# A change to a kernel

A Trainium2 kernel in raw Bass. Each change is traced through the code before it is run; then its result is given, and at the end why.

## The inputs

From the reference program:

~~~python
kernel_name = 'mk_conv_seq_d2_conv_nchw64_b81aa8'
~~~

The reference program's inputs, by name, type and shape:

~~~text
x: float32 [16, 64, 192, 192]
L0_conv_Ws: float32 [9, 64]
L0_conv_bs: float32 [9]
L0_conv_W1: float32 [12, 64]
L0_conv_b1: float32 [12]
L0_conv_W2: float32 [576, 12]
L0_conv_b2: float32 [576]
L0_conv_std_ch: float32 [576]
L0_conv_Wc: float32 [64, 64, 3, 3]
L0_conv_bc: float32 [64]
L1_conv_sw1: float32 [9, 64]
L1_conv_sb1: float32 [9]
L1_conv_sstd1: float32 [9]
L1_conv_cw1_1: float32 [12, 64]
L1_conv_cb1_1: float32 [12]
L1_conv_cw2_1: float32 [576, 12]
L1_conv_cb2_1: float32 [576]
L1_conv_cstd1: float32 [576]
L1_conv_sw2: float32 [9, 64]
L1_conv_sb2: float32 [9]
L1_conv_sstd2: float32 [9]
L1_conv_cw1_2: float32 [12, 64]
L1_conv_cb1_2: float32 [12]
L1_conv_cw2_2: float32 [576, 12]
L1_conv_cb2_2: float32 [576]
L1_conv_cstd2: float32 [576]
~~~

## The kernel

This version passes the check below. Parts that the changes do not touch are left out, as marked.

~~~python
from contextlib import ExitStack
import numpy as np
import concourse.bass as bass
from concourse import mybir
F32 = mybir.dt.float32
BF16 = mybir.dt.bfloat16
ALU = mybir.AluOpType
ACT = mybir.ActivationFunctionType
AX_X = mybir.AxisListType.X
ds = bass.ds
IMAGES, C, H, W = 16, 64, 192, 192
TAPS, MID = 9, 12
P = 128
HALVES = 2
HROWS = H // HALVES
PITCH = W + 1
IMG = (HROWS + 2) * PITCH + 2
ROWS = 4
TILE = ROWS * W
TILES = HROWS // ROWS
CHUNK = TILE // 2
PPITCH = 256
PARTS = 3
FILTERS = PARTS * HALVES * TAPS
DDFS = 3
PER_IMAGE = DDFS * TILES
PIECE = 2 * ROWS
PIECES = HROWS // PIECE
QUARTERS = 4
BORDERS = 4
SLOPE = 0.1
EPS = 1e-10
TINY = 2.0 ** -63
STD_SPATIAL = 1.4142135623730951 / 3
CF_STEPS = 5
PRIMED = 2
RESIDUAL = "residual"
ADDED = ((1, 2, 3, 4, 5, 6, 7), (1, 3, 4, 6, 7), (RESIDUAL, 1, 3, 4, 6, 7))
SLOTS = ({1: 2, 2: 3, 3: 4, 4: 5, 5: 6, 6: 7, 7: 8}, {1: 2, 3: 3, 4: 4, 6: 2, 7: 3, 5: 7, 8: 8})
TAP2_SLOTS = (5, 6)
ADDS = tuple(len(a) for a in ADDED)
SHARED = TILES - 2
PAIRS = H // 2
HPAIRS = PAIRS // 2
BLOCKS = 6
CONV_GROUPS = TILES
STORES = CONV_GROUPS + 1
HOME = STORES * 2 * 16
MEAN_PARTS = PIECES + 2 * CONV_GROUPS + 1
def ddf_stack_kernel(nc, x, wspatial_in, bspatial_in, w1_in, b1_in, w2_in, tabs_in, wconv_in, bconv_in,
                     ident_in, wvar_in, wcopy_in, masks_in, out):
    ctx = ExitStack()
    nc.disable_value_cache = True
    with ctx:
        def sb(name, shape, dt=F32):
            return ctx.enter_context(nc.sbuf_tensor(name, shape, dt))
        def pb(name, shape):
            return ctx.enter_context(nc.psum_tensor(name, shape, F32))
        def sem(name):
            return ctx.enter_context(nc.semaphore(name))
        img_a = sb("img_a", [P, IMG])
        img_b = sb("img_b", [P, IMG])
        prod = sb("prod", [P, 9, TILE])
        wcopy_f32 = prod[:, 0:2, :].rearrange("p a n -> p (a n)")[:, 0:TAPS * P]
        result = sb("result", [P, 2, TILE])
        conv_pairs = sb("conv_pairs", [P, HALVES, CHUNK])
        conv_rows = sb("conv_rows", [P, TILE])
        squares = sb("squares", [P, CHUNK])
        rstd = sb("rstd", [P, CHUNK])
        high = sb("high", [P, CHUNK], BF16)
        middle = sb("middle", [P, CHUNK], BF16)
        filters = sb("filters", [P, 2, CHUNK], BF16)
        wfilt = sb("wfilt", [P, DDFS, 2, P])
        wvar = sb("wvar", [P, P])
        ident = sb("ident", [P, P])
        wcopy = sb("wcopy", [P, TAPS, P], BF16)
        wconv = sb("wconv", [P, BLOCKS, P])
        bconv = sb("bconv", [P, 1])
        w1 = sb("w1", [P, DDFS, 32])
        b1 = sb("b1", [32 * DDFS, 1])
        w2 = sb("w2", [32 * DDFS, TAPS, C])
        tabs = sb("tabs", [P, 3, DDFS, TAPS])
        masks = sb("masks", [P, 4])
        wspatial = sb("wspatial", [P, DDFS, TAPS])
        wmean = sb("wmean", [P, DDFS])
        bspatial = sb("bspatial", [1, DDFS, TAPS])
        bmean = sb("bmean", [1, DDFS])
        brow = prod[0:1, 8, 0:DDFS * P].rearrange("p (d m) -> p d m", d=DDFS)
        bcol = sb("bcol", [P, DDFS])
        sums = sb("sums", [P, TILES])
        mean_parts = sb("mean_parts", [P, MEAN_PARTS])
        x_sums = mean_parts[:, 0:PIECES]
        pooled = sb("pooled", [P, 1])
        hidden = sb("hidden", [32 * DDFS, 1])
        cf_raw = sb("cf_raw", [P, TAPS])
        w2_mean = prod[0:32 * DDFS, 7, 0:C]
        b2_mean = sb("b2_mean", [P, DDFS])
        cf_sq = sb("cf_sq", [P, TAPS])
        cf_var = sb("cf_var", [P, 1])
        cf_std = sb("cf_std", [P, 1])
        cf_inv = sb("cf_inv", [P, 1])
        cf = sb("cf", [P, TAPS])
        spread = [pb(f"spread{i}", [P, ROWS * PPITCH]) for i in range(2)]
        acc = pb("acc", [P, ROWS * PPITCH])
        p_filt = pb("p_filt", [P, 512])
        p_var = pb("p_var", [P, 512])
        normed = p_var[:, 0:CHUNK]
        rest = normed
        p_hidden = spread[1][:, 0:1]
        p_cf = spread[1][:, 2 * PPITCH:2 * PPITCH + TAPS]
        consts_in = sem("consts_in")
        zeroed = sem("zeroed")
        prep = sem("prep")
        channel_prep = sem("channel_prep")
        bias_rows = sem("bias_rows")
        bias_psum = sem("bias_psum")
        weights_ready = sem("weights_ready")
        x_first = [sem(f"x_first{i}") for i in range(QUARTERS)]
        x_in = sem("x_in")
        x_summed = sem("x_summed")
        edge_zeroed = sem("edge_zeroed")
        paired = [sem(f"paired{i}") for i in range(2)]
        halo_a = sem("halo_a")
        halo_b = sem("halo_b")
        filt_ready = sem("filt_ready")
        squares_ready = sem("squares_ready")
        var_ready = sem("var_ready")
        inv_step = sem("inv_step")
        normed_ready = sem("normed_ready")
        high_ready = sem("high_ready")
        rest_ready = sem("rest_ready")
        middle_ready = sem("middle_ready")
        split_ready = sem("split_ready")
        spread_ready = sem("spread_ready")
        product_ready = sem("product_ready")
# ... lines 136 to 152 left out
        def added(im, ddf, i=0):
            return im * (TILES * sum(ADDS)) + (TILES * sum(ADDS[:ddf]) + PRIMED) + i * ADDS[ddf]
        def rows(img, r, count, dv):
            return img[:, ds(r * PITCH + dv, count * PITCH)].rearrange("p (r w) -> p r w", w=PITCH)[:, :, 0:W]
        def psum_rows(t, r=0, count=ROWS):
            return t[:, r * PPITCH:(r + count) * PPITCH].rearrange("p (r w) -> p r w", w=PPITCH)[:, :, 0:W]
        def flat(t):
            return t.rearrange("p (r w) -> p r w", w=W)
        def zero_borders(eng, img):
            last = (HROWS + 1) * PITCH
            for part in (img[:, 0:last + PITCH].rearrange("p (r w) -> p r w", w=PITCH)[:, :, 0:1],
                         img[:, last + PITCH:IMG], img[:, 1:PITCH], img[:, last + 1:last + PITCH]):
                eng.memset(part, 0.0).then_inc(zeroed, 1)
        def half_groups(k):
            return 2 * ({0: CONV_GROUPS - 2, CONV_GROUPS - 1: CONV_GROUPS - 1}.get(k, k - 1) if isinstance(k, int)
                        else k - 1)
        def stores(k):
            return {0: CONV_GROUPS - 2, CONV_GROUPS - 1: STORES - 1}.get(k, k - 1) if isinstance(k, int) else k - 1
        def started(i, first):
            return not isinstance(i, int) or i >= first
        def tiles(eng, step, peeled=2, opened=False):
            if not opened:
                step(0, 0, 0, edge=True)
            step(1, 0, 1, edge=True)
            if peeled == 4:
                step(2, 1, 0)
                step(3, 1, 1)
            for pair in range(peeled // 2, TILES // 2 - 1):
                step(2 * pair, pair, 0)
                step(2 * pair + 1, pair, 1)
            step(TILES - 2, TILES // 2 - 1, 0)
            step(TILES - 1, TILES // 2 - 1, 1, last=True)
# ... lines 185 to 187 left out
        def _(sp):
# ... lines 189 to 195 left out
            def load(image, start, count, signal):
                for half in range(HALVES):
                    above = 1 if isinstance(start, int) and start == 0 and half == 1 else 0
                    below = 1 if isinstance(start, int) and start + count == HROWS and half == 0 else 0
                    n = count + above + below
                    dst = img_a[half * C:(half + 1) * C, ds((start + 1 - above) * PITCH + 1, n * PITCH)]
                    sp.dma_start(dst.rearrange("p (r w) -> p r w", w=PITCH)[:, :, 0:W],
                                 x[ds(image, 1), :, ds(half * HROWS + start - above, n), :]
                                 .rearrange("b c r w -> (b c) r w")).then_inc(signal, 16)
            def image_body(im, more):
                base = im * PER_IMAGE
                def pair_rows(i, par):
                    sp.wait_ge(tile_done, base + i + 1 + PRIMED)
                    for half in range(HALVES):
                        tile = flat(result[half * C:(half + 1) * C, par, :])
                        for low in range(2):
                            slot = 2 * i + half * HPAIRS + low
                            dst = img_b[(1 - low) * C:(2 - low) * C, ds(slot * PITCH + 1, 2 * PITCH)]
                            sp.dma_start(dst.rearrange("p (r w) -> p r w", w=PITCH)[:, :, 0:W],
                                         tile[:, low::2, :]).then_inc(paired[par], 16)
                def unpair(k, half):
                    sp.wait_ge(conv_staged, im * (2 * CONV_GROUPS) + half_groups(k) + half + 1 + PRIMED)
                    for odd in range(2):
                        dst = flat(conv_rows[half * C:(half + 1) * C, :])[:, odd::2, :]
                        sp.dma_start(dst, flat(conv_pairs[odd * C:(odd + 1) * C, half, :]))\
                          .then_inc(conv_home[half], 16)
                def unpair_group_0():
                    for part in range(2):
                        sp.wait_ge(conv_staged, im * (2 * CONV_GROUPS) + half_groups(0) + part + 1 + PRIMED)
                        for half in range(HALVES):
                            for odd in range(2):
                                row = (2 if part == half else 0) + odd
                                sp.dma_start(conv_rows[half * C:(half + 1) * C, row * W:(row + 1) * W],
                                             conv_pairs[odd * C:(odd + 1) * C, part, half * W:(half + 1) * W])\
                                  .then_inc(conv_home[part], 16)
                def ddf1_step(i, pair, par, edge=False, last=False):
                    if started(i, 1):
                        pair_rows(i - 1, 1 - par)
                    if started(i, 3):
                        unpair(i - 2, 0)
                        unpair(i - 2, 1)
# ... lines 237 to 252 left out
                def store(i, par):
                    sp.wait_ge(tile_done, base + 2 * TILES + i + 1 + PRIMED)
                    for half in range(HALVES):
                        dst = out[ds(im, 1), :, ds(i * ROWS + half * HROWS, ROWS), :]
                        sp.dma_start(dst.rearrange("b c r w -> (b c) (r w)"),
                                     result[half * C:(half + 1) * C, par, :]).then_inc(stored[par], 16)
                def turn(piece):
                    if started(piece, 1):
                        store(2 * piece - 2, 0)
                        store(2 * piece - 1, 1)
                    if more:
                        sp.wait_ge(sum_step, added(im, 2, 2 * piece + 1) + 1)
                        if not isinstance(piece, int) or piece < SHARED // 2:
                            sp.wait_ge(residual_added, im * SHARED + 2 * piece + 2 + PRIMED)
                        sp.wait_ge(x_in, (im * PIECES + piece) * (HALVES * 16) + PRIMED)
                        load(im + 1, piece * PIECE, PIECE, x_in)
                turn(0)
                for piece in range(1, PIECES - 1):
                    turn(piece)
                turn(PIECES - 1)
                store(TILES - 2, 0)
                store(TILES - 1, 1)
# ... lines 275 to 283 left out
        def _(pool):
            zero_borders(nc.gpsimd, img_a)
            pool.wait_ge(weights_ready, 1)
            with pool.Fori(0, IMAGES) as im:
                for ddf in range(DDFS):
                    base = im * PER_IMAGE + ddf * TILES
                    def step(i, par, last=False, ddf=ddf, base=base):
                        total = prod[:, par, :]
                        for k, tap in enumerate(ADDED[ddf]):
                            if tap == RESIDUAL:
                                pool.wait_ge(product_ready, (base + i) * TAPS + 1 + PRIMED)
                                count = ROWS if last else ROWS // 2
                                nc.gpsimd.tensor_tensor(out=flat(total[:, 0:count * W]),
                                                        in0=flat(total[:, 0:count * W]),
                                                        in1=rows(img_a, i * ROWS + 1, count, 1),
                                                        op=ALU.add).then_inc(sum_step, 1)
                                continue
                            pool.wait_ge(product_ready, (base + i) * TAPS + tap + 1 + PRIMED)
                            if k:
                                pool.wait_ge(sum_step, added(im, ddf, i) + k)
                            nc.gpsimd.tensor_tensor(out=total, in0=total, in1=prod[:, SLOTS[ddf > 0][tap], :],
                                                    op=ALU.add).then_inc(sum_step, 1)
                    for pair in range(SHARED // 2):
                        step(2 * pair, 0)
                        step(2 * pair + 1, 1)
                    step(SHARED, 0, last=True)
                    step(SHARED + 1, 1, last=True)
        @block.scalar
        def _(act):
            nc.scalar.preload_act_table_set("natural_log_exp_and_others")
            act.wait_ge(weights_ready, 1)
            def invert(m, ddf):
                act.wait_ge(filt_ready, m + 1)
                nc.scalar.activation(squares[:], p_filt[:, 0:CHUNK], ACT.Square,
                                     bias=bcol[:, ddf:ddf + 1]).then_inc(squares_ready, 1)
                act.wait_ge(var_ready, m + 1)
                act.wait_ge(normed_ready, m + PRIMED)
                nc.scalar.activation(rstd[:], p_var[:, 0:CHUNK], ACT.Ln, bias=masks[:, 3:4]).then_inc(inv_step, 1)
                act.wait_ge(inv_step, 4 * m + 1)
                nc.scalar.activation(rstd[:], rstd[:], ACT.Exp, scale=0.5).then_inc(inv_step, 1)
                act.wait_ge(inv_step, 4 * m + 2)
                nc.scalar.activation(rstd[:], rstd[:], ACT.Ln, bias=masks[:, 2:3]).then_inc(inv_step, 1)
                act.wait_ge(inv_step, 4 * m + 3)
                nc.scalar.activation(rstd[:], rstd[:], ACT.Exp, scale=-1.0).then_inc(inv_step, 1)
            def round_parts(m):
                act.wait_ge(normed_ready, m + 1 + PRIMED)
                nc.scalar.activation(high[:], normed, ACT.Copy).then_inc(high_ready, 1)
                act.wait_ge(rest_ready, m + 1)
                nc.scalar.activation(middle[:], rest, ACT.Copy).then_inc(middle_ready, 1)
            def sum_x(piece):
                v = img_a[:, ds((piece * PIECE + 1) * PITCH + 1, PIECE * PITCH)]
                nc.scalar.activation(v, v, ACT.Copy, accum_out=x_sums[:, ds(piece, 1)]).then_inc(x_summed, 1)
            def channel_filters(im, ddf, meanwhile=lambda: None):
                q = slice(32 * ddf, 32 * ddf + 32)
                act.wait_ge(hidden_psum, im * DDFS + ddf + 1)
                nc.scalar.activation(hidden[q, :], p_hidden[q, :], ACT.Relu, bias=b1[q, :],
                                     scale=1.0 / (H * W)).then_inc(hidden_ready, 1)
                meanwhile()
                act.wait_ge(cf_step, (im * DDFS + ddf) * CF_STEPS + 2)
                nc.scalar.activation(cf_std[:], cf_var[:], ACT.Ln, bias=masks[:, 3:4],
                                     scale=1.0 / (TAPS - 1)).then_inc(cf_std_step, 1)
                act.wait_ge(cf_std_step, (im * DDFS + ddf) * 2 + 1)
                nc.scalar.activation(cf_std[:], cf_std[:], ACT.Exp, scale=0.5).then_inc(cf_std_step, 1)
            def stage(im, k, half):
                q = half_groups(k) + half
                act.wait_ge(conv_ready, im * (2 * CONV_GROUPS) + q + 1)
                if half == 0:
                    act.wait_ge(conv_stored, im * STORES + stores(k) + PRIMED)
                nc.scalar.activation(flat(conv_pairs[:, half, :]), psum_rows(acc, 2 * half, 2), ACT.Copy,
                                     accum_out=mean_parts[:, ds(PIECES + q, 1)]).then_inc(conv_staged, 1)
            def open_image(im, meanwhile=lambda: None):
                channel_filters(im, 0)
                invert(im * PER_IMAGE + 1, 0)
                meanwhile()
                round_parts(im * PER_IMAGE + 1)
            def image_body(im, more):
                for ddf in range(DDFS):
                    base = im * PER_IMAGE + ddf * TILES
# ... lines 362 to 367 left out
                    def finish(i, pair, par, ddf=ddf, base=base):
                        if ddf == 2:
                            act.wait_ge(stored[par], (im * (TILES // 2) + pair) * (HALVES * 16) + PRIMED)
                        act.wait_ge(acc_ready, im * (2 * TILES) + (ddf - 1) * TILES + i + 1)
                        if ddf == 1:
                            nc.scalar.activation(rows(img_b, i * ROWS + 1, ROWS, 1), psum_rows(acc), ACT.Relu,
                                                 accum_out=sums[:, ds(i, 1)]).then_inc(tile_done, 1)
                        else:
                            nc.scalar.activation(flat(result[:, par, :]), psum_rows(acc),
                                                 ACT.Copy).then_inc(tile_done, 1)
                    def step(i, pair, par, edge=False, last=False, ddf=ddf, base=base, finish=finish):
                        if ddf and not edge:
                            finish(i - 2, pair - 1, par)
                        follows = (ddf if not last else (None, 2, 0 if more else None)[ddf])
                        if follows is not None:
                            invert(base + i + 1, follows)
                        if ddf == 0 and started(i, 3):
                            stage(im, i - 2, 0)
                        if follows is not None:
                            round_parts(base + i + 1)
                        if ddf == 2 and more and par == 1 and started(i, 3):
                            act.wait_ge(x_in, (im * PIECES + pair) * (HALVES * 16) + PRIMED)
                            sum_x(pair - 1)
                        if ddf == 0 and started(i, 3):
                            stage(im, i - 2, 1)
                        if ddf == 2 and more and last:
                            act.wait_ge(x_in, (im + 1) * (PIECES * HALVES * 16) + PRIMED)
                            sum_x(PIECES - 1)
                    tiles(act, step, 2 if ddf else 4, opened=(ddf == 0))
                    if ddf == 0:
                        for k in (CONV_GROUPS - 2, 0):
                            for half in range(HALVES):
                                stage(im, k, half)
                        stage(im, CONV_GROUPS - 1, 0)
                    else:
                        finish(TILES - 2, TILES // 2 - 1, 0)
                        if ddf == 2 and more:
                            open_image(im + 1, lambda finish=finish: finish(TILES - 1, TILES // 2 - 1, 1))
                        else:
                            finish(TILES - 1, TILES // 2 - 1, 1)
            for piece in range(PIECES):
                if piece % (PIECES // QUARTERS) == 0:
                    act.wait_ge(x_first[piece * QUARTERS // PIECES], HALVES * 16)
                sum_x(piece)
            invert(0, 0)
# ... lines 413 to 418 left out
        def _(dve):
# ... lines 420 to 422 left out
            dve.wait_ge(consts_in, 12 * 16)
            nc.vector.tensor_reduce(wmean[:], wspatial[:], AX_X, ALU.add).then_inc(prep, 1)
            nc.vector.tensor_reduce(bmean[:], bspatial[:], AX_X, ALU.add).then_inc(prep, 1)
            dve.wait_ge(prep, 4)
            nc.vector.tensor_scalar(wmean[:], wmean[:], -1.0 / TAPS, None, ALU.mult).then_inc(prep, 1)
            nc.vector.tensor_scalar(bmean[:], bmean[:], -1.0 / TAPS, None, ALU.mult).then_inc(prep, 1)
            dve.wait_ge(prep, 6)
            for d in range(DDFS):
                nc.vector.tensor_scalar(wspatial[:, d, :], wspatial[:, d, :], wmean[:, d:d + 1], None,
                                        ALU.add).then_inc(prep, 1)
                nc.vector.tensor_scalar(bspatial[:, d, :], bspatial[:, d, :], bmean[:, d:d + 1], None,
                                        ALU.add).then_inc(prep, 1)
            dve.wait_ge(prep, 6 + 2 * DDFS)
            for d in range(DDFS):
# ... lines 437 to 445 left out
            nc.vector.tensor_copy(wcopy[:].rearrange("p a n -> p (a n)"), wcopy_f32).then_inc(prep, 1)
            nc.vector.tensor_tensor(out=tabs[:, 1], in0=tabs[:, 1], in1=tabs[:, 2], op=ALU.mult).then_inc(prep, 1)
            dve.wait_ge(bias_psum, 1)
            nc.vector.tensor_copy(bcol[:], p_filt[:, 0:DDFS]).then_inc(prep, 1)
            nc.vector.tensor_reduce(w2_mean, w2[:].rearrange("q t c -> q c t"), AX_X, ALU.add).then_inc(channel_prep, 1)
            nc.vector.tensor_reduce(b2_mean[:], tabs[:, 0], AX_X, ALU.add).then_inc(channel_prep, 1)
            dve.wait_ge(channel_prep, 2)
            nc.vector.tensor_scalar(w2_mean, w2_mean, -1.0 / TAPS, None, ALU.mult).then_inc(channel_prep, 1)
            nc.vector.tensor_scalar(b2_mean[:], b2_mean[:], -1.0 / TAPS, None, ALU.mult).then_inc(channel_prep, 1)
            dve.wait_ge(channel_prep, 4)
            for tap in range(TAPS):
                nc.vector.tensor_tensor(out=w2[:, tap, :], in0=w2[:, tap, :], in1=w2_mean,
                                        op=ALU.add).then_inc(channel_prep, 1)
            for d in range(DDFS):
                nc.vector.tensor_scalar(tabs[:, 0, d, :], tabs[:, 0, d, :], b2_mean[:, d:d + 1], None,
                                        ALU.add).then_inc(channel_prep, 1)
            dve.wait_ge(channel_prep, 4 + TAPS + DDFS)
            nc.vector.tensor_scalar(mean_parts[:, MEAN_PARTS - 1:], bconv[:], float(H * W // 2), None,
                                    ALU.mult).then_inc(prep, 1)
            dve.wait_ge(prep, 6 + 2 * DDFS + DDFS * 2 * PARTS * HALVES + 4)
            nc.vector.memset(sums[:], 0.0).then_inc(weights_ready, 1)
            dve.wait_ge(weights_ready, 1)
            def normalise(m, ddf):
                dve.wait_ge(inv_step, 4 * m + 4)
                nc.vector.scalar_tensor_tensor(out=normed, in0=p_filt[:, 0:CHUNK], scalar=bcol[:, ddf:ddf + 1],
                                               in1=rstd[:], op0=ALU.add, op1=ALU.mult).then_inc(normed_ready, 1)
            def take_high(m):
                dve.wait_ge(high_ready, m + 1)
                nc.vector.scalar_tensor_tensor(out=rest, in0=high[:], scalar=masks[:, 0:1], in1=normed,
                                               op0=ALU.mult, op1=ALU.add).then_inc(rest_ready, 1)
            def take_middle(m, par):
                dve.wait_ge(middle_ready, m + 1)
                nc.vector.scalar_tensor_tensor(out=filters[:, par, :], in0=middle[:], scalar=masks[:, 1:2],
                                               in1=rest, op0=ALU.mult, op1=ALU.add).then_inc(split_ready, 1)
            def mean(im, ddf):
                done, count = ((x_summed, im * PIECES + PIECES),
                               (conv_staged, (im + 1) * (2 * CONV_GROUPS) + PRIMED),
                               (tile_done, im * PER_IMAGE + 2 * TILES + PRIMED))[ddf]
                dve.wait_ge(done, count)
                nc.vector.tensor_reduce(pooled[:], (x_sums, mean_parts[:], sums[:])[ddf],
                                        AX_X, ALU.add).then_inc(pooled_ready, 1)
            def channel_filters(im, ddf):
                at = (im * DDFS + ddf) * CF_STEPS
                dve.wait_ge(cf_psum, im * DDFS + ddf + 1)
                nc.vector.tensor_tensor(out=cf_raw[:], in0=p_cf, in1=tabs[:, 0, ddf, :],
                                        op=ALU.add).then_inc(cf_step, 1)
                dve.wait_ge(cf_step, at + 1)
                nc.vector.scalar_tensor_tensor(out=cf_sq[:], in0=cf_raw[:], scalar=1.0, in1=cf_raw[:], op0=ALU.mult,
                                               op1=ALU.mult, accum_out=cf_var[:]).then_inc(cf_step, 1)
                dve.wait_ge(cf_std_step, (im * DDFS + ddf) * 2 + 2)
                nc.vector.tensor_scalar(cf_std[:], cf_std[:], EPS, None, ALU.add).then_inc(cf_step, 1)
                dve.wait_ge(cf_step, at + 3)
                nc.vector.reciprocal(cf_inv[:], cf_std[:]).then_inc(cf_step, 1)
                dve.wait_ge(cf_step, at + 4)
                nc.vector.scalar_tensor_tensor(out=cf[:], in0=cf_raw[:], scalar=cf_inv[:, 0:1],
                                               in1=tabs[:, 1, ddf, :], op0=ALU.mult,
                                               op1=ALU.mult).then_inc(cf_step, 1)
                dve.wait_ge(cf_step, at + 5)
            def image_body(im, more):
                def total(i, par):
                    dve.wait_ge(sum_step, added(im, 0, i) + ADDS[0])
                    nc.vector.tensor_tensor(out=result[:, par, :], in0=prod[:, par, :], in1=result[:, par, :],
                                            op=ALU.add).then_inc(total_ready, 1)
                def leaky(i, par):
                    dve.wait_ge(total_ready, im * TILES + i + 1)
                    nc.vector.scalar_tensor_tensor(out=result[:, par, :], in0=result[:, par, :],
                                                   scalar=SLOPE, in1=result[:, par, :], op0=ALU.mult,
                                                   op1=ALU.max).then_inc(tile_done, 1)
                def conv_store(k, r, at=0, count=ROWS):
                    homes = stores(k) + (2 if isinstance(k, int) and k == 0 else 1)
                    for half in range(HALVES):
                        dve.wait_ge(conv_home[half], im * HOME + homes * 32 + PRIMED)
                    nc.vector.scalar_tensor_tensor(out=rows(img_a, r + 1, count, 1),
                                                   in0=flat(conv_rows[:, at * W:(at + count) * W]),
                                                   scalar=bconv[:, 0:1], in1=rows(img_a, r + 1, count, 1),
                                                   op0=ALU.add, op1=ALU.add).then_inc(conv_stored, 1)
                for ddf in range(DDFS):
                    base = im * PER_IMAGE + ddf * TILES
                    if ddf == 0:
                        nc.vector.memset(img_b[C:P, PAIRS * PITCH + 1:PAIRS * PITCH + 1 + W], 0.0)\
                          .then_inc(edge_zeroed, 1)
                    else:
                        if ddf == 1:
                            normalise(base, ddf)
# ... lines 530 to 536 left out
                        dve.wait_ge((halo_a, halo_b)[ddf - 1], im * 32 + 32)
                    def step(i, pair, par, edge=False, last=False, ddf=ddf, base=base):
                        n = base + i
                        first = edge and par == 0
                        for tap in range(TAPS):
                            if tap == 0:
# ... lines 543 to 545 left out
                            elif tap == 8 and ddf == 0:
                                dst = result[:, par, :]
                            else:
                                dst = prod[:, SLOTS[ddf > 0][tap], :]
                            if ddf == 0 and 1 <= tap <= 7 and not first:
# ... lines 551 to 562 left out
                            nc.vector.scalar_tensor_tensor(
                                out=flat(dst), in0=rows(source[ddf], i * ROWS + tap // 3, ROWS, tap % 3),
                                scalar=cf[:, tap:tap + 1], in1=psum_rows(spread[(par + tap) % 2]),
                                op0=ALU.mult, op1=ALU.mult).then_inc(product_ready, 1)
                            if ddf == 2 and tap == 7 and not (isinstance(i, int) and i >= SHARED):
                                dve.wait_ge(product_ready, n * TAPS + 6 + PRIMED)
                                row = prod[:, SLOTS[1][5], (ROWS - 1) * W:]
                                nc.vector.tensor_tensor(out=flat(row), in0=flat(row),
                                                        in1=rows(img_a, i * ROWS + ROWS, 1, 1),
                                                        op=ALU.add).then_inc(row_added, 1)
                            if ddf == 0 and not first:
                                if tap == 1:
# ... lines 575 to 580 left out
                            if follows is not None:
# ... lines 582 to 585 left out
                                if tap == 6:
                                    take_middle(n + 1, 1 - par)
                    tiles(dve, step, 2 if ddf else 4)
                    if ddf == 0:
                        dve.wait_ge(product_ready, (base + TILES) * TAPS + PRIMED)
# ... lines 591 to 595 left out
                        conv_store(0, HROWS - 2, 2, 2)
                    if ddf == 2 and more:
                        mean(im + 1, 0)
                        channel_filters(im + 1, 0)
# ... lines 600 to 608 left out
        def _(pe):
            pe.wait_ge(bias_rows, DDFS * 2 * PARTS * HALVES)
            for d in range(DDFS):
                mm = nc.tensor.matmul(p_filt[:, d:d + 1], lhsT=brow[:, d, :], rhs=ident[0:1, 0:1], start=True, stop=True)
            mm.then_inc(bias_psum, 1)
            pe.wait_ge(weights_ready, 1)
            def filt(m, i, ddf):
                pe.wait_ge(normed_ready, m + PRIMED)
                for chunk in range(2):
                    q = slice(chunk * P // 2, (chunk + 1) * P // 2)
                    mm = nc.tensor.matmul(flat(p_filt[q, 0:CHUNK]), lhsT=wfilt[:, ddf, chunk, q],
                                          rhs=rows(source[ddf], i * ROWS + 2 * chunk + 1, 2, 1),
                                          start=True, stop=True)
                mm.then_inc(filt_ready, 1)
            def variance(m):
                pe.wait_ge(squares_ready, m + 1)
                nc.tensor.matmul(p_var[:, 0:CHUNK], lhsT=wvar[:], rhs=squares[:], start=True,
                                 stop=True).then_inc(var_ready, 1)
            def add(slot, chunk, start=False, stop=False):
                return nc.tensor.matmul(psum_rows(acc, 2 * chunk, 2), lhsT=ident[:],
                                        rhs=flat(prod[:, slot, chunk * CHUNK:(chunk + 1) * CHUNK]),
                                        start=start, stop=stop)
            def spread_filter(n, par, tap, first, ddf_of_all):
                first = first and tap < 2
                pe.wait_ge(product_ready, n * TAPS + (0 if first else tap - 1) + PRIMED)
                if first and tap == 1:
                    pe.wait_ge(cf_step, ddf_of_all * CF_STEPS + 1)
                for chunk in range(2):
                    c = slice(chunk * P // 2, (chunk + 1) * P // 2)
                    mm = nc.tensor.matmul(psum_rows(spread[(par + tap) % 2], 2 * chunk, 2),
                                          lhsT=wcopy[c, tap, :], rhs=flat(filters[c, par, :]),
                                          start=True, stop=True)
                mm.then_inc(spread_ready, 1)
            def open_image(im, meanwhile=lambda tap: None):
                channel_filters(im, 0)
                n = im * PER_IMAGE
                pe.wait_ge(split_ready, n + 1)
                for tap in range(TAPS):
                    spread_filter(n, 0, tap, True, im * DDFS)
                    if tap == 0:
                        filt(n + 1, 1, 0)
                    if tap == 2:
                        variance(n + 1)
                    meanwhile(tap)
                    if tap == TAPS - 1:
                        filt(n + 2, 2, 0)
            def channel_filters(im, ddf):
                q = slice(32 * ddf, 32 * ddf + 32)
                pe.wait_ge(pooled_ready, im * DDFS + ddf + 1)
                nc.tensor.matmul(p_hidden[q, :], lhsT=w1[:, ddf, :], rhs=pooled[:], start=True,
                                 stop=True).then_inc(hidden_psum, 1)
                pe.wait_ge(hidden_ready, im * DDFS + ddf + 1)
                for half in range(HALVES):
                    for tap in range(TAPS):
                        mm = nc.tensor.matmul(p_cf[half * C:(half + 1) * C, tap:tap + 1], lhsT=w2[q, tap, :],
                                              rhs=hidden[q, :], start=True, stop=True)
                mm.then_inc(cf_psum, 1)
            def convolve(slot, count, out_ap, blocks=range(BLOCKS)):
                for block in blocks:
                    mm = nc.tensor.matmul(out_ap, lhsT=wconv[:, block, :],
                                          rhs=rows(img_b, slot + block // 3, count, block % 3),
                                          start=(block == 0), stop=(block == BLOCKS - 1))
                return mm
            def image_body(im, more):
                def group(k, half, blocks=range(BLOCKS)):
                    if blocks[0] == 0:
                        pe.wait_ge(conv_staged, im * (2 * CONV_GROUPS) + half_groups(k) + half - 1 + PRIMED)
                    mm = convolve(2 * k - 1 + half * HPAIRS, 2, psum_rows(acc, 2 * half, 2), blocks)
                    if blocks[-1] == BLOCKS - 1:
                        mm.then_inc(conv_ready, 1)
                for ddf in range(DDFS):
# ... lines 680 to 682 left out
                    def accumulate(i, par, tap, ddf=ddf, base=base):
                        if tap == 1:
                            pe.wait_ge(tile_done, base + i + PRIMED)
                            add(SLOTS[1][5], 0, start=True)
                        if tap == 3:
                            if ddf == 2 and not (isinstance(i, int) and i >= SHARED):
                                pe.wait_ge(row_added, im * SHARED + i + 1)
                            add(SLOTS[1][5], 1, start=True)
                        if tap == 4:
                            add(SLOTS[1][8], 0)
                            add(SLOTS[1][8], 1)
                        if tap == 5:
                            add(TAP2_SLOTS[par], 0)
                            add(TAP2_SLOTS[par], 1)
                        if tap == 6:
                            if ddf == 2 and not (isinstance(i, int) and i >= SHARED):
                                nc.tensor.matmul(psum_rows(acc, 2, 1), lhsT=ident[:],
                                                 rhs=rows(img_a, i * ROWS + 3, 1, 1), start=False,
                                                 stop=False).then_inc(residual_added, 1)
                            pe.wait_ge(sum_step, added(im, ddf, i) + ADDS[ddf])
                            add(par, 0, stop=True)
                        if tap == 7:
                            add(par, 1, stop=True).then_inc(acc_ready, 1)
                    def step(i, pair, par, edge=False, last=False, ddf=ddf, base=base,
                             accumulate=accumulate, group=group):
                        n = base + i
                        first = edge and par == 0
                        last_but_one = isinstance(i, int) and i == TILES - 2
                        pe.wait_ge(split_ready, n + 1)
                        for tap in range(TAPS):
                            spread_filter(n, par, tap, edge and par == 0, im * DDFS + ddf)
                            follows = (ddf if not last else (None, 2, 0 if more else None)[ddf])
                            if follows is not None:
                                if tap == 0 and first:
                                    filt(n + 1, 0 if last else i + 1, follows)
                                if tap == 2:
                                    variance(n + 1)
                            after = (None if last else ddf if not last_but_one else (None, 2, 0 if more else None)[ddf])
                            if tap == TAPS - 1 and last_but_one and ddf == 2 and more:
                                pe.wait_ge(x_summed, (im + 1) * PIECES + 1)
                            if tap == TAPS - 1 and after is not None:
                                filt(n + 2, 0 if last_but_one else i + 2, after)
                            if ddf and not (edge and par == 0):
                                accumulate(i - 1, 1 - par, tap)
                            if ddf == 0 and 1 <= tap < 7 and started(i, 3):
                                half, blocks = ((0, (1, 2)), (0, (3,)), (0, (4, 5)),
                                                (1, (0, 1)), (1, (2, 3)), (1, (4, 5)))[tap - 1]
                                group(i - 2, half, blocks)
                            if ddf == 0 and tap == 7 and started(i, 2):
                                for p, count in ((par, pair), (1 - par, pair if par == 0 else pair + 1)):
                                    pe.wait_ge(paired[p], (im * (TILES // 2) + count) * (2 * HALVES * 16) + PRIMED)
                                group(i - 1, 0, (0,))
                            if ddf == 0 and tap == 8 and last:
                                group(i - 1, 0, (1, 2))
                    tiles(pe, step, 2 if ddf else 4, opened=(ddf == 0))
                    if ddf == 0:
                        group(CONV_GROUPS - 2, 0, (3, 4, 5))
                        group(CONV_GROUPS - 2, 1)
                        pe.wait_ge(paired[1], (im + 1) * (TILES // 2 * 2 * HALVES * 16) + PRIMED)
                        before = im * (2 * CONV_GROUPS) + half_groups(0) - 1
                        pe.wait_ge(conv_staged, before + PRIMED)
                        convolve(HPAIRS - 1, 2, psum_rows(acc, 0, 2)).then_inc(conv_ready, 1)
                        pe.wait_ge(conv_staged, before + 1 + PRIMED)
                        pe.wait_ge(edge_zeroed, im + 1)
                        convolve(0, 1, psum_rows(acc, 2, 1))
                        convolve(PAIRS - 1, 1, psum_rows(acc, 3, 1)).then_inc(conv_ready, 1)
                        group(CONV_GROUPS - 1, 0)
                        group(CONV_GROUPS - 1, 1, (0, 1, 2, 3))
                        pe.wait_ge(conv_stored, im * STORES + stores(CONV_GROUPS - 1) + PRIMED)
                        filt(base + TILES, 0, 1)
                        group(CONV_GROUPS - 1, 1, (4,))
                        variance(base + TILES)
                        group(CONV_GROUPS - 1, 1, (5,))
                    if ddf == 2 and more:
                        def last_sum(tap, accumulate=accumulate, base=base):
                            if tap == 1:
                                pe.wait_ge(product_ready, (base + TILES) * TAPS + PRIMED)
                            for turn in ((), (1, 3), (4,), (5,), (6,), (7,), (), (), ())[tap]:
                                accumulate(TILES - 1, 1, turn)
                        open_image(im + 1, last_sum)
                    elif ddf:
                        pe.wait_ge(product_ready, (base + TILES) * TAPS + PRIMED)
                        for tap in range(TAPS):
                            accumulate(TILES - 1, 1, tap)
            pe.wait_ge(x_summed, 1)
            filt(0, 0, 0)
            variance(0)
            open_image(0)
            with pe.Fori(0, IMAGES - 1) as im:
                image_body(im, True)
            image_body(IMAGES - 1, False)
def kernel(x, L0_conv_Ws, L0_conv_bs, L0_conv_W1, L0_conv_b1, L0_conv_W2, L0_conv_b2, L0_conv_std_ch,
# ... lines 775 to 819 left out
    masks = np.zeros((P, 4), f32)
# ... lines 821 to 836 left out
    args = [nc.dram_tensor(f"in_{k}", v.shape, mybir.dt.from_np(v.dtype), kind="ExternalInput").ap()
            for k, v in arrays.items()]
    res = nc.dram_tensor("result_dram", (IMAGES, C, H, W), F32, kind="ExternalOutput").ap()
# ... lines 840 to 843 left out
~~~

## The check

Each version is built for the chip and then run in the instruction-level simulator with its race detector on. The run must end, and the outputs must be finite and agree with the reference within bounds. A version can fail by a data race, a semaphore race, a deadlock, NaN or inf, wrong values, a read of memory that it has not written, or a refusal by the build. The simulator fills memory that was never written with NaN and refuses most reads of bytes that still belong to an earlier tile. The race detector takes semaphore waits and drains, with what follows from them, as order. Queue order serves between TensorE's matmuls and transposes, except in the row-tile case below; on another engine it does not order a compute instruction's write after an earlier compute instruction's read, whatever the distance. It also counts as data races, when nothing orders them, two engines on one PSUM bank and 32-partition quadrant, reads included; two matmuls from different row tiles of one tiling mode into one bank and quadrant; and two Pool instructions in which different Q7 cores both read or both write the same 16 partitions, the cores being counted from each operand's start partition. A wait on an engine's compute instruction covers its earlier compute instructions. Most reads of SBUF or PSUM bytes last written under another tensor's name are refused, padding included.

## Change 1, to the kernel above

~~~diff
--- before.py
+++ after.py
@@ -67,7 +67,9 @@
         conv_rows = sb("conv_rows", [P, TILE])
         squares = sb("squares", [P, CHUNK])
         rstd = sb("rstd", [P, CHUNK])
+        normed = sb("normed", [P, CHUNK])
         high = sb("high", [P, CHUNK], BF16)
+        rest = squares
         middle = sb("middle", [P, CHUNK], BF16)
         filters = sb("filters", [P, 2, CHUNK], BF16)
         wfilt = sb("wfilt", [P, DDFS, 2, P])
@@ -104,8 +106,6 @@
         acc = pb("acc", [P, ROWS * PPITCH])
         p_filt = pb("p_filt", [P, 512])
         p_var = pb("p_var", [P, 512])
-        normed = p_var[:, 0:CHUNK]
-        rest = normed
         p_hidden = spread[1][:, 0:1]
         p_cf = spread[1][:, 2 * PPITCH:2 * PPITCH + TAPS]
         consts_in = sem("consts_in")
@@ -327,9 +327,9 @@
                 nc.scalar.activation(rstd[:], rstd[:], ACT.Exp, scale=-1.0).then_inc(inv_step, 1)
             def round_parts(m):
                 act.wait_ge(normed_ready, m + 1 + PRIMED)
-                nc.scalar.activation(high[:], normed, ACT.Copy).then_inc(high_ready, 1)
+                nc.scalar.activation(high[:], normed[:], ACT.Copy).then_inc(high_ready, 1)
                 act.wait_ge(rest_ready, m + 1)
-                nc.scalar.activation(middle[:], rest, ACT.Copy).then_inc(middle_ready, 1)
+                nc.scalar.activation(middle[:], rest[:], ACT.Copy).then_inc(middle_ready, 1)
             def sum_x(piece):
                 v = img_a[:, ds((piece * PIECE + 1) * PITCH + 1, PIECE * PITCH)]
                 nc.scalar.activation(v, v, ACT.Copy, accum_out=x_sums[:, ds(piece, 1)]).then_inc(x_summed, 1)
@@ -467,16 +467,16 @@
             dve.wait_ge(weights_ready, 1)
             def normalise(m, ddf):
                 dve.wait_ge(inv_step, 4 * m + 4)
-                nc.vector.scalar_tensor_tensor(out=normed, in0=p_filt[:, 0:CHUNK], scalar=bcol[:, ddf:ddf + 1],
+                nc.vector.scalar_tensor_tensor(out=normed[:], in0=p_filt[:, 0:CHUNK], scalar=bcol[:, ddf:ddf + 1],
                                                in1=rstd[:], op0=ALU.add, op1=ALU.mult).then_inc(normed_ready, 1)
             def take_high(m):
                 dve.wait_ge(high_ready, m + 1)
-                nc.vector.scalar_tensor_tensor(out=rest, in0=high[:], scalar=masks[:, 0:1], in1=normed,
+                nc.vector.scalar_tensor_tensor(out=rest[:], in0=high[:], scalar=masks[:, 0:1], in1=normed[:],
                                                op0=ALU.mult, op1=ALU.add).then_inc(rest_ready, 1)
             def take_middle(m, par):
                 dve.wait_ge(middle_ready, m + 1)
                 nc.vector.scalar_tensor_tensor(out=filters[:, par, :], in0=middle[:], scalar=masks[:, 1:2],
-                                               in1=rest, op0=ALU.mult, op1=ALU.add).then_inc(split_ready, 1)
+                                               in1=rest[:], op0=ALU.mult, op1=ALU.add).then_inc(split_ready, 1)
             def mean(im, ddf):
                 done, count = ((x_summed, im * PIECES + PIECES),
                                (conv_staged, (im + 1) * (2 * CONV_GROUPS) + PRIMED),
~~~

### Trace

1. Hunks in order.
- Allocations: adds SBUF `normed` [128, 384] fp32 (1536 bytes per partition). `rest = squares` makes `rest` the same SBUF tensor as `squares`.
- PSUM: drops the views `normed = p_var[:, 0:CHUNK]` and `rest = normed`. `p_var` now holds only the variance.
- `round_parts` (ScalarE): reads SBUF `normed[:]` and `rest[:]`. The semaphores are the same.
- `normalise`, `take_high`, `take_middle` (VectorE): write `normed`, write `rest` (the bytes of `squares`), and read `rest`. The semaphores are the same.
No wait is added or moved.

2. Space. Large tensors, bytes per partition:
- img_a and img_b: (98*193+2)*4 = 75664 each, 151328.
- prod 27648 → 178976; result 6144 → 185120; conv_pairs and conv_rows 6144 → 191264.
- squares and rstd 3072 → 194336; high and middle 1536 → 195872; filters 1536 → 197408.
- wfilt 3072, wvar and ident 1024 → 201504; wcopy 2304, wconv 3072 → 206880; w1 384, w2 2304, tabs 324 → 209892.
- The small ones (masks 16, wspatial and bspatial 216, sums 96, mean_parts 244, the cf and bias columns) are about 756 → 210648.
With `normed` the total is 212184. The Trainium skill's SBUF page gives about 208 KiB usable, 212992 bytes. Rounding every tensor to 32 bytes adds about 488, giving 212672, which still fits. Lines 136 to 152 are left out, and the sum rests on the printed allocations. It is tight, with no overflow shown.

3. Operand legality. `take_high` now has `high` (bf16, SBUF), `masks[:, 0:1]` and `normed` (fp32, SBUF), all from partition 0. VectorE and ScalarE may read and write these. `normalise` has `p_filt` as its one PSUM tensor input. Nothing here is refused.

4. First writers. `normed` is first written by `normalise(0)`, and `round_parts` waits for `normed_ready` at m+1+PRIMED. `rest` is written by `take_high(m)` before `rest_ready`. It has the handle and name of `squares`, so no read meets a foreign name. Closed.

5. Does `take_high(m)` overwrite `squares` before `variance(m)` has read it? The chain is the matmul's `.then_inc(var_ready, 1)`, then ScalarE's `wait_ge(var_ready, m + 1)`, then `inv_step` 4m+4, then `normalise(m)`, `high_ready` and `take_high(m)`. `act.wait_ge(var_ready, m + 1)` closes it.

6. Does `normalise(m+1)` overwrite `normed` while `take_high(m)` or the `high` copy reads it? `dve.wait_ge(inv_step, 4 * m + 4)` for m+1 covers ScalarE work that follows its `wait_ge(rest_ready, m + 1)`. Both readers are complete by then. Closed.

7. May `invert(m+1)` write `squares` before the readers of `rest(m)` are done? The readers are ScalarE's `activation(middle[:], rest[:], ...)` and VectorE's `take_middle(m)`. The only wait directly ahead of the Square is `act.wait_ge(filt_ready, m + 1)`, with m the new index. What `filt` follows therefore decides it.

8. m = 0 to 1. `filt(n + 1, 1, 0)` is issued at tap 0 of `open_image(0)`, after `pe.wait_ge(split_ready, n + 1)` = 1. That covers `take_middle(0)`, and through its wait on `middle_ready` the ScalarE read too. Square(1) is ordered.

9. m = 1 to 2. `filt(n + 2, 2, 0)` is issued at tap 8 of `open_image(0)`.
- The PE waits before it include `split_ready` 1 and, from `spread_filter(0, 0, 8, ...)`, `product_ready` 0*9 + 7 + 2 = 9. In `filt(2)` itself the wait is `normed_ready` 2 + 2 = 4, which is `normalise(1)`.
- Product count 7 above the primed value means taps 0 to 6 have completed.
- On VectorE the product of tap 6 comes first, and afterwards `if tap == 6: take_middle(n + 1, 1 - par)`. The wait for seven products therefore stops just before `take_middle(1)`. Only the eighth product, tap 7, would imply it.
- `filt(2)` can thus finish and raise `filt_ready` to 3 while `take_middle(1)` is still waiting or reading `squares`.

10. Does ScalarE hold Square(2) otherwise? Its order is `invert(1)`, `round_parts(1)`, then step 1 with `ddf` 0, `edge=True`, which calls `invert(base + 2, 0)` at once. `finish` is skipped for ddf 0, and `stage` needs `started(i, 3)`. The wait in `round_parts(1)` is `rest_ready` 2, signalled by `take_high(1)`, which precedes `take_middle(1)`. The `normed_ready` wait in `invert` comes after the Square. Nothing on ScalarE waits on `split_ready` 2.

11. Middle trip, n = 10 in ddf 0. `filt(12)` follows `product_ready` 10*9+7+2 = 99, while `take_middle(11)` comes after the product that makes 99. ScalarE passes `stage(im, 8, 1)`, whose `conv_ready` comes from PE tap 6, whose product wait is even earlier. Square(12) is unordered again. For ddf 1 and 2, `finish(i - 2)` waits for `acc_ready` raised at PE tap 7, again before any wait that implies `take_middle`. At the tail, `last_but_one` issues `filt(n + 2, 0, after)` at the same tap, giving the same gap.

12. The ScalarE read of `rest(m)` has the same gap. The `middle` copy and the next Square are on one queue, but by the check a ScalarE queue does not order a write after an earlier read. The copy's own signal is `middle_ready`, consumed by `take_middle`, which step 9 showed is not covered.

13. Before the change, `rest` lay in `p_var`, next overwritten by `variance(m+1)`. Except at the tail of ddf 0, that comes at tap 2 of the following PE step, after `wait_ge(split_ready, n + 1)` for that step, which covers `take_middle(m)`. The alias onto `squares` moves the overwrite ahead of that wait. Part of VectorE's `step` is left out, but a wait there cannot make the PE or ScalarE wait for `take_middle`, and the printed increments place it after product 7.

14. Ranking: first and on every schedule, an unordered pair on `squares`, ScalarE Square(2) against VectorE `take_middle(1)`, and against ScalarE's own `middle` read. Wrong filter values could follow only if the timing hits, and space is a distant risk. The forecast is a data race.

Verdict before the run: it fails with a data race (chance of passing: 5 in 100).

### Result

The version failed with a data race.

~~~text
RaceCondition: Single-core race (core 0)
WRITE(squares) without proper synchronization with prior op READ(squares) which is DVE instruction #129, but this WRITE is only synchronized with DVE instructions through #128.
Prior Instruction I-14984 : DVE TensorScalarPtr wait:S[middle_ready]>=R[DVE_tmp_14981] out=[dt.bfloat16@filters_set+384:[[768, 128], [1, 384]]] in=[dt.bfloat16@middle_set:[[384, 128], [1, 384]], dt.float32@masks_set+1:[[4, 128], [1, 1]], dt.float32@squares_set:[[384, 128], [1, 384]]] op0=AluOpType.mult reverse0=False op1=AluOpType.add reverse1=False apply_transpose=False is_tensor_scalar_addr=False is_scalar_tensor_tensor=True is_tensor_tensor_scan=False negate_second_output=False  update:S[split_ready]++1
Current Instruction I-8087 : ACT Activation wait:S[filt_ready]>=R[Activation_tmp_8084] out=[dt.float32@squares_set:[[384, 128], [1, 384]]] in=[dt.float32@p_filt_set:[[512, 128], [1, 384]], dt.float32@bcol_set:[[3, 128], [1, 1]], 1, 0] func=ActivationFunctionType.Square  update:S[squares_ready]++1
~~~

## Trying a fix

Steps 7 to 10 found it: WRITE(squares) is ScalarE's Square, READ(squares) is VectorE instruction #129, `take_middle`, and order reaches only #128. A repair needs `split_ready` at m before Square(m); through `middle_ready` that also covers the `middle` copy of step 12.

~~~diff
--- before.py
+++ after.py
@@ -314,4 +314,6 @@
             act.wait_ge(weights_ready, 1)
             def invert(m, ddf):
+                if started(m, 1):
+                    act.wait_ge(split_ready, m)
                 act.wait_ge(filt_ready, m + 1)
                 nc.scalar.activation(squares[:], p_filt[:, 0:CHUNK], ACT.Square,
~~~

Count m on `split_ready` means `take_middle(0)` to `take_middle(m - 1)` are complete, so Square(m) follows both readers of `rest`. `started(m, 1)` skips only the literal first tile, which has no earlier reader. A deadlock is the new risk, but `filt(m)` already depends on the product before `take_middle(m - 1)`, whose `middle_ready` comes from earlier ScalarE work. Left-out VectorE lines between them leave a small doubt. Space does not change. Chance of passing: 91 in 100.

The patched version passed the check.

The run confirms that the wait on `split_ready` closes the race and that no deadlock appears in the simulator; the patched version was not run on a chip. It cures the fault and keeps both the SBUF `normed` and the `rest` alias. It gives up the overlap of the next Square with `take_middle`. The doubt in the forecast about left-out VectorE lines was a guess at unseen code.

## Why change 1 failed

The deciding rule comes from the check: only semaphore waits and drains, with what follows from them, order one engine against another.

In the original, `rest` lay in `p_var`. Its next writer in a tile step, `variance(n + 1)`, stands behind `pe.wait_ge(split_ready, n + 1)`.

The Trainium skill's architecture page calls unsynchronised access to one memory a real hazard, so a chip is exposed too. Whether the timing hits there is not known.

The trace in hindsight. Step 9 decided it, with the wait that ends just before `take_middle(1)`, and step 10 holds too.

Step 11 is false in part: "At the tail, `last_but_one` issues `filt(n + 2, 0, after)` at the same tap". For ddf 0, `after` is `(None, 2, 0 if more else None)[0]`, which is None. The next call, `filt(base + TILES, 0, 1)`, comes only after the ddf 0 steps. The claim holds for ddf 1, and for ddf 2 when `more`.

The run reached the simulator, so step 2's space doubt is settled: the build accepted the buffers. Step 12's second hazard, the ScalarE `middle` read, is not named by the message. The patched version lacks it, because `split_ready` covers that copy through `middle_ready`.

To carry over. When a temporary is moved onto another buffer, find that buffer's next writer and check that the waits ahead of it, with what follows from them, cover every reader of the temporary. A product count that ends at the instruction just before that reader does not cover it.
